# A change to a kernel

A Trainium2 kernel in raw Bass. Each change is traced through the code before it is run; then its result is given, and at the end why.

## The inputs

From the reference program:

~~~python
kernel_name = 'mk_decoder_postln_d4_seqx_r4_c4b520'
~~~

The reference program's inputs, by name, type and shape:

~~~text
x: float32 [8, 256, 256]
ctx_1024: float32 [8, 77, 256]
L0_attn_qkv_w: float32 [256, 768]
L0_attn_qkv_b: float32 [768]
L0_attn_w1_write: float32 [256, 64]
L0_attn_w2_write: float32 [256, 64]
L0_attn_w1_read: float32 [256, 64]
L0_attn_w2_read: float32 [256, 64]
L0_attn_kv_geo_w: float32 [256, 512]
L0_attn_out_w: float32 [256, 256]
L0_attn_out_b: float32 [256]
L0_attn_kv_gate: float32 []
L0_attn_mem_scale: float32 [16]
L0_attn_decay_logits: float32 [16]
L0_xattn_ln1_w: float32 [256]
L0_xattn_ln1_b: float32 [256]
L0_xattn_ln2_w: float32 [256]
L0_xattn_ln2_b: float32 [256]
L0_xattn_Wq: float32 [256, 1024]
L0_xattn_Wkv: float32 [256, 2048]
L0_xattn_Wo: float32 [1024, 256]
L0_ffn_router_w: float32 [256, 8]
L0_ffn_w1: float32 [8, 256, 256]
L0_ffn_w2: float32 [8, 256, 256]
L0_ffn_shared_gate_up: float32 [256, 512]
L0_ffn_shared_down: float32 [256, 256]
L0_ffn_shared_gate_w: float32 [256, 1]
L1_attn_Wq: float32 [256, 256]
L1_attn_bq: float32 [256]
L1_attn_Wk: float32 [256, 256]
L1_attn_bk: float32 [256]
L1_attn_Wv: float32 [256, 256]
L1_attn_bv: float32 [256]
L1_xattn_ln1_g: float32 [256]
L1_xattn_ln1_b: float32 [256]
L1_xattn_ln2_g: float32 [256]
L1_xattn_ln2_b: float32 [256]
L1_xattn_Wq: float32 [256, 1024]
L1_xattn_Wkv: float32 [256, 2048]
L1_xattn_Wo: float32 [1024, 256]
L1_ffn_expert_sel: float32 [16, 256]
L1_ffn_keys: float32 [16, 256, 64]
L1_ffn_values: float32 [16, 64, 256]
L1_ffn_route_scale: float32 [1]
L2_attn_Wq_w: float32 [256, 256]
L2_attn_Wq_b: float32 [256]
L2_attn_Wk_w: float32 [256, 256]
L2_attn_Wk_b: float32 [256]
L2_attn_Wv_w: float32 [256, 256]
L2_attn_Wv_b: float32 [256]
L2_attn_Wo_w: float32 [256, 256]
L2_attn_Wo_b: float32 [256]
L2_xattn_Wq: float32 [256, 256]
L2_xattn_bq: float32 [256]
L2_xattn_Wk: float32 [256, 256]
L2_xattn_bk: float32 [256]
L2_xattn_Wv: float32 [256, 256]
L2_xattn_bv: float32 [256]
L2_xattn_Wp: float32 [256, 256]
L2_xattn_bp: float32 [256]
L2_ffn_rhs: float32 [256, 256]
L3_attn_W_in: float32 [1024, 256]
L3_attn_b_in: float32 [1024]
L3_attn_W_gate: float32 [512, 256]
L3_attn_b_gate: float32 [512]
L3_attn_W_out: float32 [256, 512]
L3_attn_b_out: float32 [256]
L3_attn_A_log: float32 [512, 16]
L3_attn_B_mat: float32 [512, 16]
L3_attn_C_mat: float32 [512, 16]
L3_attn_D_vec: float32 [512]
L3_xattn_Wq: float32 [256, 256]
L3_xattn_bq: float32 [256]
L3_xattn_Wk: float32 [256, 256]
L3_xattn_bk: float32 [256]
L3_xattn_Wv: float32 [256, 256]
L3_xattn_bv: float32 [256]
L3_xattn_Wo: float32 [256, 256]
L3_xattn_bo: float32 [256]
L3_ffn_gate_w: float32 [256, 8]
L3_ffn_w1: float32 [8, 256, 1024]
L3_ffn_w2: float32 [8, 1024, 256]
~~~

## The kernel

This version passes the check below. Parts that the changes do not touch are left out, as marked.

~~~python
from collections import namedtuple
from contextlib import ExitStack
import numpy as np
import concourse.bass as bass
from concourse import mybir
F32 = mybir.dt.float32
BF16 = mybir.dt.bfloat16
I32 = mybir.dt.int32
U32 = mybir.dt.uint32
ALU = mybir.AluOpType
ACT = mybir.ActivationFunctionType
AX = mybir.AxisListType
P = 128
B = 8
T = 256
D = 256
C = D // P
TT = T // P
N = B * T
H = 16
HU = 4
HT = P // 16
LW = P // H
CTX = 77
EPS = 1e-5
MASKED = -1e30
# ... lines 27 to 32 stand in the diff
XK = CTX + T
VA64 = XD + 1
INT8_MAX = 127.0
ROUND = 1.5 * 2.0 ** 23
CAP = 320
E3 = 8
F3 = 1024
ZERO_ROW = E3 * CAP
_PI = [0, 0, 0, 1, 1, 2]
_PJ = [1, 2, 3, 2, 3, 3]
_WI = [2, 3, 1, 0, 2, 0]
_WJ = [3, 1, 2, 3, 0, 1]
def columns(parts):
    at, out = 0, {}
    for name, n in parts:
        out[name] = (at, n)
        at += n
    return out
CONST = columns([("ident", 128), ("causal", 128), ("causal_t", 128), ("block", 128), ("tri", 128), ("ones", 128),
                 ("steps", 256), ("past", 256), ("iota", 16), ("neg_half", 16), ("half", 64), ("row", 1),
                 ("head", HT), ("line_head", H), ("even", 1), ("odd", 1)])
_XATT = [("wq", C * XI), ("wkv", C * 2 * XI), ("wo", (XI // P) * D),
         ("ctx_w", D), ("ctx_b", D), ("lat_w", D), ("lat_b", D)]
_MHA = [("wq", C * D), ("wk", C * D), ("wv", C * D), ("wo", C * D), ("bq", C), ("bk", C), ("bv", D), ("bo", D),
        ("bk_even", C), ("bk_odd", C)]
PACK = [
    columns([("wq", C * D), ("bq", C), ("nat", C * 1024), ("nat_b", 512), ("write1", C * 192), ("write2", C * 192),
# ... lines 60 to 75 left out
def part(image, table, name, chunks=None):
    at, n = table[name]
    v = image[:, at:at + n]
    return v.rearrange("p (c n) -> p c n", c=chunks) if chunks else v
def tail_dve(nc, S, dve, meanwhile=None):
    for tt in range(TT):
        nc.vector.bn_stats(S.bst[:, tt, :], S.ysb[:, tt, :])
    dve.drain()
    for tt in range(TT):
        last = nc.vector.bn_aggr(S.mv[:, tt, :], S.bst[:, tt, :])
    last.then_inc(S.ln_stat, 1)
# ... lines 87 to 92 left out
    for tt in range(TT):
        last = nc.vector.tensor_scalar(S.yn[:, tt, :], S.ysb[:, tt, :], S.mv[:, tt, 0:1], S.rstd[:, tt:tt + 1],
                                       ALU.subtract, ALU.mult)
    last.then_inc(S.yn_ready_pe, 1)
    dve.drain().then_inc(S.yn_ready_pool, 1)
def pool_rstd(nc, S, pool):
    pool.wait_ge(S.ln_stat, 1)
    pool.sem_inc(S.ln_stat, -1)
    nc.gpsimd.tensor_scalar(S.rstd[:], S.mv[:, :, 1], EPS, None, ALU.add)
    pool.drain()
    nc.gpsimd.tensor_tensor(S.rstd[:], S.rstd[:], part(S.const, CONST, "neg_half")[:, 0:TT], ALU.pow)\
        .then_inc(S.ln_rstd, 1)
def tail_pool(nc, S, pool, b):
# ... lines 106 to 108 left out
    nc.gpsimd.tensor_copy(S.x_nat[:, bass.ds(b * TT, TT), :], S.yn[:]).then_inc(S.yn_free, 1)
def tail_pe(nc, S, pe, slot):
# ... lines 111 to 113 left out
        for tt in range(TT):
            last = nc.tensor.transpose(S.O[:, slot, (c * TT + tt) * P:(c * TT + tt + 1) * P],
                                       S.yn[:, tt, c * P:(c + 1) * P], S.ident)
    last.then_inc(S.yt_full, 1)
def tail_act(nc, S, act, slot, b):
    act.wait_ge(S.yt_full, 1)
    act.sem_inc(S.yt_full, -1)
    act.sem_inc(S.yn_free, 1)
    nc.scalar.activation(S.x_t[:, :, bass.ds(b * T, T)],
                         S.O[:, slot, :].rearrange("p (c t) -> p c t", c=C), ACT.Copy).then_inc(S.o_free[slot], 1)
def pool_residual(nc, S, pool, b, bias=None):
# ... lines 125 to 130 left out
        for tt in range(TT):
            last = nc.gpsimd.tensor_tensor(S.xres[:, tt, :], S.x_nat[:, bass.ds(b * TT + tt, 1), :].rearrange("p a d -> p (a d)"), bias, ALU.add)
        last.then_inc(S.xres_ready, 1)
def dve_output(nc, S, dve, slot, meanwhile=None):
    dve.wait_ge(S.y_full, 1)
    dve.sem_inc(S.y_full, -1)
# ... lines 137 to 142 left out
def sync_x(nc, S, sp, b):
    sp.wait_ge(S.xc_free, 1)
    sp.sem_inc(S.xc_free, -1)
    sp.dma_start(S.xc[:, :, 1:1 + T], S.x_t[:, :, bass.ds(b * T, T)]).then_inc(S.xc_ready, 16)
def prefetch(nc, S, sp, k):
    if k < len(PACK):
        n = sum(w for _, w in PACK[k].values())
        sp.dma_start(S.arena[k % 2][:, 0:n], S.packs[k]).then_inc(S.weights_ready[k], 16)
def pe_units(nc, S, pe, n_units, scores, transposes, product, o_slot, beside, before=()):
    for u in range(n_units + 1):
        if 1 <= u < n_units - 1:
            if u + 1 in before:
                before[u + 1]()
            scores(u + 1).then_inc(S.s_full, 1)
# ... lines 157 to 202 left out
def attention16(nc, S, k, scale, mask=None, cross=False, out=True, geometry=False):
    W, TB = S.arena[k % 2], PACK[k]
# ... lines 205 to 216 left out
    with ExitStack() as ctx:
        def sb(name, shape, dt=F32):
            return ctx.enter_context(nc.sbuf_tensor(f"{name}_{k}", shape, dt))
# ... lines 220 to 223 left out
        prob_t = sb("prob_t", [P, 2, 2, TT, HU // 2, P])
        neg_max = sb("neg_max", [P, 2, 4])
        rec = sb("rec", [P, 2, 4])
        attn = sb("attn", [P, TT, D])
        attn_t = sb("attn_t", [P, TT, C, P])
# ... lines 229 to 245 left out
        block = ctx.enter_context(nc.Block())
# ... lines 247 to 258 left out
        def _(pe):
            wq = part(W, TB, "wq", C)
# ... lines 261 to 264 left out
            def transposed(dst, w, x):
                for t in range(C):
                    for c in range(C):
                        last = nc.tensor.matmul(dst[:, t * T:t * T + x.shape[2]], w[:, c, t * P:(t + 1) * P], x[:, c, :],
                                                start=(c == 0), stop=(c == C - 1))
                return last
# ... lines 271 to 274 left out
            def scores(u):
# ... lines 276 to 304 left out
            def product(u):
# ... lines 306 to 316 left out
            def queries():
                if not geometry:
                    pe.wait_ge(S.xc_ready, 32 if cross else 16)
                    pe.sem_inc(S.xc_ready, -(32 if cross else 16))
                pe.wait_ge(S.r_free[0], 1)
                pe.sem_inc(S.r_free[0], -1)
                transposed(S.R[:, 0, :], wq, S.xc[:, :, 1:1 + T]).then_inc(S.q_full, 1)
            def keys(t):
# ... lines 325 to 327 left out
                wk = part(W, TB, "wk", C)
# ... lines 329 to 332 left out
            def values():
                pe.wait_ge(S.t_free[0], 1)
                pe.sem_inc(S.t_free[0], -1)
                wv = part(W, TB, "wv", C)
# ... lines 337 to 485 left out
            def exps(u):
                n = len(key_range(units[u][0])) * kn
                for t in range(HU):
                    last = nc.scalar.activation(prob[:, u % 2, t * n:(t + 1) * n], S.R[:, u % 2, t * n:(t + 1) * n], ACT.Exp,
                                                bias=neg_max[:, u % 2, t:t + 1])
                return last
# ... lines 492 to 643 left out
            def keys():
                dve.wait_ge(S.k_full, 1)
                dve.sem_inc(S.k_full, -1)
                nc.vector.scalar_tensor_tensor(
                    k_own[:, 0, :, :], S.R[:, 1, 0:key_tiles * kn].unsqueeze(1).to_broadcast([P, HT, key_tiles * kn]),
                    part(W, TB, "bk")[:, 0:1], own, ALU.add, ALU.mult).then_inc(S.r_free[1], 1)
# ... lines 650 to 802 left out
def settle(engine, mark, total):
    engine.wait_ge(mark, total)
    engine.sem_inc(mark, -total)
def cross16(nc, S, k, scale):
    W, TB, M = S.arena[k % 2], PACK[k], S.marks
    used = sum(n for _, n in TB.values())
    NK = B * CTX
    with ExitStack() as ctx:
        def sb(name, shape, dt=F32):
            return ctx.enter_context(nc.sbuf_tensor(f"{name}_{k}", shape, dt))
        v2 = W[:, used:used + B * H * 32].rearrange("p (b h m) -> p b h m", b=B, h=H)
        k_pad = W[:, used + B * H * 32:used + B * H * 32 + 4 * NK].rearrange("p (c n) -> p c n", c=4)
        prob_t = sb("prob_t", [P, C, 4, 2, T])
        k_nat = prob_t[:, 0, :, :, :].rearrange("p j s q -> p (j s q)")[:, 0:2 * NK].rearrange("p (t n) -> p t n", t=C)
        q_pad = sb("q_pad", [P, 3, 4, T])
        neg_max = sb("neg_max", [P, TT, H])
        neg_t = sb("neg_t", [H, T])
        rec = sb("rec", [P, C * T])
        attn_t = sb("attn_t", [P, 2, C, T])
        xres = sb("xres_own", [P, 2, TT, D])
        ones2 = sb("ones2", [P, 2, 32])
        bq_s = sb("bq_s", [P, C])
        S_q, S_y, S_num, S_den = S.T[:, 0, :], S.T[:, 1, :], S.O[:, 0, :], S.O[:, 1, :]
        def bank(j):
            return S.R[:, j // 2, j % 2 * BANK:(j % 2 + 1) * BANK]
        block = ctx.enter_context(nc.Block())
        @block.sync
        def _(sp):
            def queries(b):
                sp.wait_ge(M.q_sb, b + 1)
                sp.dma_start(q_pad[0:112, b % 3, 1:4:2, :], q_pad[16:128, b % 3, 0:4:2, :]).then_inc(M.q_dma, 16)
# ... lines 834 to 861 left out
            def keys(t):
                for at, n in ((0, BANK), (BANK, NK - BANK)):
                    for c in range(C):
                        last = nc.tensor.matmul(S.R[:, t, at:at + n], wk[:, c, t * P:(t + 1) * P],
                                                S.ctx_t[:, c, at:at + n], start=(c == 0), stop=(c == C - 1))
                last.then_inc(M.k_full, 1)
# ... lines 868 to 893 left out
            def maxima_transposed(b):
                pe.wait_ge(M.max_done, 2 * b + 2)
                pe.wait_ge(M.q_sb, min(b + 2, B))
                for qt in range(TT):
                    last = nc.tensor.transpose(S_q[0:H, qt * P:(qt + 1) * P], neg_max[:, qt, :], S.ident)
                last.then_inc(M.neg_full, 1)
# ... lines 900 to 986 left out
            def queries(b):
                act.wait_ge(M.q_full, b + 1)
                for t in range(C):
                    last = nc.scalar.activation(q_pad[:, b % 3, 2 * t, :], S_q[:, t * T:(t + 1) * T], ACT.Identity,
                                                bias=bq_s[:, t:t + 1], scale=scale)
                last.then_inc(M.q_sb, 1)
            def exps(b, t):
                act.wait_ge(M.st_full, 2 * b + t + 1)
                nc.scalar.activation(prob_t[0:CTX, t, :, :, :].rearrange("p j s q -> p (j s q)"),
                                     S.R[0:CTX, :, :].rearrange("p a n -> p (a n)"), ACT.Exp).then_inc(M.exp_done, 1)
            def maxima(b):
                act.wait_ge(M.neg_full, b + 1)
                nc.scalar.activation(neg_t[:], S_q[0:H, 0:T], ACT.Copy).then_inc(M.neg_sb, 1)
            def transposed(b):
                act.wait_ge(M.yt_full, b + 1)
                nc.scalar.activation(S.x_t[:, :, b * T:(b + 1) * T], S_y.rearrange("p (c t) -> p c t", c=C), ACT.Copy)\
                    .then_inc(M.xt_done, 1)
# ... lines 1004 to 1029 left out
            def maxima(b, qt):
                dve.wait_ge(M.s_full, 2 * b + qt + 1)
                nc.vector.tensor_reduce(neg_max[:, qt, :].rearrange("p (j c) -> p j c", j=4),
                                        S.R[:].rearrange("p a (e n) -> p (a e) n", e=2)[:, :, 0:4 * CTX]
                                        .rearrange("p j (c n) -> p j c n", c=4), AX.X, ALU.max, negate=True)\
                    .then_inc(M.max_done, 1)
            def quotient(b):
                dve.wait_ge(M.pv_full, b + 1)
                nc.vector.reciprocal(rec[:], S_den)
                dve.drain()
                nc.vector.tensor_tensor(attn_t[:, b % 2, :, :].rearrange("p c t -> p (c t)"), S_num, rec[:], ALU.mult)\
                    .then_inc(M.attn_ready, 1)
# ... lines 1042 to 1052 left out
            def normalised(b):
                dve.wait_ge(M.rstd_ready, b + 1)
                for tt in range(TT):
                    last = nc.vector.tensor_scalar(S.x_nat[:, b * TT + tt, :], S.ysb[:, tt, :], S.mv[:, tt, 0:1],
                                                   S.rstd[:, tt:tt + 1], ALU.subtract, ALU.mult)
                last.then_inc(M.yn_ready, 1)
            dve.wait_ge(S.weights_ready[k], 16)
            nc.vector.tensor_scalar(bq_s[:], part(W, TB, "bq"), scale, None, ALU.mult).then_inc(M.setup, 1)
# ... lines 1061 to 1093 left out
            def residual(b):
                for tt in range(TT):
                    last = nc.gpsimd.tensor_tensor(xres[:, b % 2, tt, :], S.x_nat[:, b * TT + tt, :], bo, ALU.add)
                last.then_inc(M.xres_ready, 1)
# ... lines 1098 to 1105 left out
                nc.gpsimd.tensor_tensor(S.rstd[:], S.rstd[:], part(S.const, CONST, "neg_half")[:, 0:TT], ALU.pow)\
# ... lines 1107 to 1110 left out
def causal16(nc, S, k, scale):
    W, TB, M = S.arena[k % 2], PACK[k], S.marks
    used = sum(n for _, n in TB.values())
    with ExitStack() as ctx:
        def sb(name, shape, dt=F32):
            return ctx.enter_context(nc.sbuf_tensor(f"{name}_{k}", shape, dt))
        q_pad = W[:, used:used + 3 * 4 * T].rearrange("p (b c n) -> p b c n", b=3, c=4)
        k_pad = W[:, used + 12 * T:used + 24 * T].rearrange("p (b c n) -> p b c n", b=3, c=4)
        prob_t = sb("prob_t", [P, 3, 4 * BANK])
        v2 = sb("v2", [P, 2, TT, H, 32])
        k_nat = sb("k_nat", [P, C, T])
        neg_max = sb("neg_max", [P, TT, H])
        neg_t = sb("neg_t", [H, T])
        rec = sb("rec", [P, C * T])
        attn_t = sb("attn_t", [P, 2, C, T])
        xres = sb("xres_own", [P, 2, TT, D])
        ones2 = sb("ones2", [P, 2, 32])
        bq_s = sb("bq_s", [P, C])
        S_q, S_y, S_num, S_den = S.T[:, 0, :], S.T[:, 1, :], S.O[:, 0, :], S.O[:, 1, :]
        def bank(j):
            return S.R[:, j // 2, j % 2 * BANK:(j % 2 + 1) * BANK]
# ... lines 1132 to 1135 left out
        block = ctx.enter_context(nc.Block())
        @block.sync
        def _(sp):
            def keys(b):
                sp.wait_ge(M.k_sb, b + 1)
                sp.dma_start(k_pad[0:112, b % 3, 1:4:2, :], k_nat[16:128, :, :]).then_inc(M.k_dma, 16)
            def queries(b):
                sp.wait_ge(M.q_sb, b + 1)
                sp.dma_start(q_pad[0:112, b % 3, 1:4:2, :], q_pad[16:128, b % 3, 0:4:2, :]).then_inc(M.q_dma, 16)
# ... lines 1145 to 1158 left out
        def _(pe):
            wq, wk, wv, wo = (part(W, TB, name, C) for name in ("wq", "wk", "wv", "wo"))
            causal, causal_t = S.masks[:, 0, :], S.masks[:, 2, :]
            def queries(b, t):
# ... lines 1163 to 1177 left out
            def values(b):
# ... lines 1179 to 1185 left out
            def scores(b, f):
# ... lines 1187 to 1204 left out
                for j in range(4):
                    last = nc.tensor.matmul(bank(j).rearrange("p (m n) -> p m n", m=m)[:, :, n - P:n], S.ident_b,
                                            causal.unsqueeze(1).to_broadcast([P, m, P]), start=False, stop=True,
                                            skip_group_check=True)
                last.then_inc(M.s_full, 1)
            def maxima_transposed(b):
# ... lines 1211 to 1218 left out
            def scores_t(b, f):
# ... lines 1220 to 1227 left out
                for i, c in enumerate(range(4) if f == 2 else (2 * f, 2 * f + 1)):
                    for j in range(4):
                        nc.tensor.matmul(bank(j)[:, i * n:(i + 1) * n], k_pad[32 * j:32 * j + 17, b % 3, c, kt * P:(kt + 1) * P],
                                         q_pad[32 * j:32 * j + 17, b % 3, c, kt * P:T], start=(i == 0), stop=False,
                                         skip_group_check=True)
                m = BANK // n
                for j in range(4):
                    last = nc.tensor.matmul(bank(j).rearrange("p (m n) -> p m n", m=m)[:, :, 0:P], S.ident_b,
                                            causal_t.unsqueeze(1).to_broadcast([P, m, P]), start=False, stop=True,
                                            skip_group_check=True)
                last.then_inc(M.st_full, 1)
            def product(b, t, kt):
# ... lines 1240 to 1247 left out
                at = slice(t * T + kt * P, (t + 1) * T)
# ... lines 1249 to 1258 left out
            def output(b):
# ... lines 1260 to 1331 left out
        def _(act):
            bk_even, bk_odd = part(W, TB, "bk_even"), part(W, TB, "bk_odd")
            even, odd = part(S.const, CONST, "even"), part(S.const, CONST, "odd")
            def keys(b):
# ... lines 1336 to 1340 left out
                for t in range(C):
                    last = nc.scalar.activation(k_pad[:, b % 3, 2 * t, :], S_q[:, t * T:(t + 1) * T], ACT.Identity,
                                                bias=bk_even[:, t:t + 1], scale=even)
                last.then_inc(M.k_sb, 1)
            def queries(b):
                act.wait_ge(M.q_full, b + 1)
                for t in range(C):
                    last = nc.scalar.activation(q_pad[:, b % 3, 2 * t, :], S_q[:, t * T:(t + 1) * T], ACT.Identity,
                                                bias=bq_s[:, t:t + 1], scale=scale)
                last.then_inc(M.q_sb, 1)
            def exps(b, f):
                act.wait_ge(M.st_full, 3 * b + f + 1)
                nc.scalar.activation(prob_t[:, f, :], S.R[:].rearrange("p a n -> p (a n)"), ACT.Exp).then_inc(M.exp_done, 1)
            def maxima(b):
                act.wait_ge(M.neg_full, b + 1)
                nc.scalar.activation(neg_t[:], S_y[0:H, 0:T], ACT.Copy).then_inc(M.neg_sb, 1)
            def transposed(b):
                act.wait_ge(M.yt_full, b + 1)
                nc.scalar.activation(S.x_t[:, :, b * T:(b + 1) * T], S_y.rearrange("p (c t) -> p c t", c=C), ACT.Copy)\
                    .then_inc(M.xt_done, 1)
            act.wait_ge(S.weights_ready[k], 16)
            act.wait_ge(M.setup, 1)
# ... lines 1363 to 1386 left out
        def _(dve):
            bv = part(W, TB, "bv").rearrange("p (g m) -> p g m", m=32)
            def maxima(b, f):
                dve.wait_ge(M.s_full, 3 * b + f + 1)
                n = P if f == 0 else T
                neg = neg_max[:, min(f, 1), :].rearrange("p (j c) -> p j c", j=4)
                nc.vector.tensor_reduce(neg if f == 0 else neg[:, :, 2 * f - 2:2 * f],
                                        S.R[:].rearrange("p a (e c n) -> p (a e) c n", e=2, n=n), AX.X, ALU.max, negate=True)\
                    .then_inc(M.max_done, 1)
            def values(b):
                dve.wait_ge(M.v_full, b + 1)
# ... lines 1398 to 1403 left out
                last.then_inc(M.v_sb, 1)
            def quotient(b):
                dve.wait_ge(M.pv_full, b + 1)
                nc.vector.reciprocal(rec[:], S_den)
                dve.drain()
                nc.vector.tensor_tensor(attn_t[:, b % 2, :, :].rearrange("p c t -> p (c t)"), S_num, rec[:], ALU.mult)\
                    .then_inc(M.attn_ready, 1)
            def residual(b):
                dve.wait_ge(M.y_full, b + 1)
                dve.wait_ge(M.xres_ready, b + 1)
                nc.vector.tensor_tensor(S.ysb[:], S_y.rearrange("p (t d) -> p t d", t=TT), xres[:, b % 2, :, :], ALU.add)\
                    .then_inc(M.y_read, 1)
# ... lines 1416 to 1421 left out
                last.then_inc(M.ln_stat, 1)
            def normalised(b):
                dve.wait_ge(M.rstd_ready, b + 1)
                for tt in range(TT):
                    last = nc.vector.tensor_scalar(S.x_nat[:, b * TT + tt, :], S.ysb[:, tt, :], S.mv[:, tt, 0:1],
                                                   S.rstd[:, tt:tt + 1], ALU.subtract, ALU.mult)
                last.then_inc(M.yn_ready, 1)
            dve.wait_ge(S.weights_ready[k], 16)
            nc.vector.tensor_scalar(bq_s[:], part(W, TB, "bq"), scale, None, ALU.mult).then_inc(M.setup, 1)
# ... lines 1431 to 1435 left out
            for i in range(B + 4):
# ... lines 1437 to 1440 left out
                if 0 <= i - 2 < B:
                    quotient(i - 2)
                if i < B:
                    values(i)
                    maxima(i, 1)
                    maxima(i, 2)
                if 0 <= i - 3 < B:
                    residual(i - 3)
            settle(dve, M.v_full, B)
            settle(dve, M.s_full, 3 * B)
            settle(dve, M.pv_full, B)
            settle(dve, M.y_full, B)
            settle(dve, M.xres_ready, B)
            settle(dve, M.rstd_ready, B)
        @block.gpsimd
        def _(pool):
            bo = part(W, TB, "bo")
            def residual(b):
                for tt in range(TT):
                    last = nc.gpsimd.tensor_tensor(xres[:, b % 2, tt, :], S.x_nat[:, b * TT + tt, :], bo, ALU.add)
                last.then_inc(M.xres_ready, 1)
            nc.gpsimd.memset(k_pad[96:128, :, 1:4:2, :], 1.0)
            pool.drain().then_inc(M.pads, 1)
            pool.wait_ge(S.weights_ready[k], 16)
            residual(0)
            residual(1)
            for b in range(B):
                pool.wait_ge(M.ln_stat, b + 1)
                nc.gpsimd.tensor_scalar(S.rstd[:], S.mv[:, :, 1], EPS, None, ALU.add)
                pool.drain()
                nc.gpsimd.tensor_tensor(S.rstd[:], S.rstd[:], part(S.const, CONST, "neg_half")[:, 0:TT], ALU.pow)\
                    .then_inc(M.rstd_ready, 1)
# ... lines 1473 to 1478 stand in the diff
    units = [(qt, hp) for qt in range(TT) for hp in range(HP)]
    NU = len(units)
    LATENTS = 4
    KC = [(0, P, CTX), (1, P, CTX + P), (2, CTX, 0)]
    LC = [(t, min(P, B * CTX - t * P)) for t in range(-(-B * CTX // P))]
    def o_slot(u):
        return u % 2
    with ExitStack() as ctx:
        def sb(name, shape, dt=F32):
            return ctx.enter_context(nc.sbuf_tensor(f"{name}_{k}", shape, dt))
        ctx_n = sb("ctx_n", [P, len(LC), D])
        ctx_nt = sb("ctx_nt", [P, C, B * CTX])
        cst = sb("cst", [P, len(LC), 6])
        cmv = sb("cmv", [P, len(LC), 2])
        crs = sb("crs", [P, len(LC)])
        lat = sb("lat", [P, TT, D])
        keys_in = sb("keys_in", [P, C, XK])
# ... lines 1496 to 1499 left out
        prob_t = sb("prob_t", [P, 2, 2, 3, P])
        neg_max = sb("neg_max", [P, 2, 2])
        rec = sb("rec", [P, 2, 2])
        attn = sb("attn", [P, TT, XI])
        attn_t = sb("attn_t", [P, XI // P, T])
        block = ctx.enter_context(nc.Block())
# ... lines 1506 to 1520 left out
        def _(pe):
            wq, wkv, wo = part(W, TB, "wq", C), part(W, TB, "wkv", C), part(W, TB, "wo", XI // P)
            pe.wait_ge(S.weights_ready[k], 16)
            def context():
                pe.wait_ge(S.ctx_norm_ready, 1)
                pe.sem_inc(S.ctx_norm_ready, -1)
                for t, n in LC:
# ... lines 1528 to 1531 left out
                    last.then_inc(S.yt_full, 1)
            def scores(u):
# ... lines 1534 to 1550 left out
            def product(u):
# ... lines 1552 to 1569 left out
            def queries(j):
# ... lines 1571 to 1579 left out
                last.then_inc(S.q_full, 1)
# ... lines 1581 to 1583 left out
            def keys(first):
                for j in range(first, first + 2):
# ... lines 1586 to 1591 left out
                    last.then_inc(S.k_full, 1)
            def values():
                for kc, n, first in KC:
# ... lines 1595 to 1600 left out
                    last.then_inc(S.v_full, 1)
# ... lines 1602 to 1614 left out
            def output():
# ... lines 1616 to 1658 left out
        def _(act):
            act.wait_ge(S.weights_ready[k], 16)
            def exps(u):
                for i in range(2):
                    last = nc.scalar.activation(prob[:, u % 2, i, :], S.R[:, u % 2, i * BANK:i * BANK + XK], ACT.Exp,
                                                bias=neg_max[:, u % 2, i:i + 1])
                return last
# ... lines 1666 to 1713 left out
        def _(dve):
# ... lines 1715 to 1750 left out
            def queries(j):
                dve.wait_ge(S.q_full, 1)
                dve.sem_inc(S.q_full, -1)
                nc.vector.tensor_scalar(q_t[:, 4 * j:4 * j + 4, :].rearrange("p i t -> p (i t)"), S.R[:, j, :],
                                        XD ** -0.5, None, ALU.mult).then_inc(S.r_free[j], 1)
            def values():
# ... lines 1757 to 1762 left out
            def output(b, meanwhile=None):
# ... lines 1764 to 1809 left out
            nc.gpsimd.tensor_tensor(crs[:], crs[:], part(S.const, CONST, "neg_half")[:, 0:len(LC)], ALU.pow).then_inc(S.ctx_rstd, 1)
# ... lines 1811 to 1818 left out
    for tt in range(B * TT):
# ... lines 1820 to 1825 left out
    for tt in range(NT):
        nc.vector.max(top[:, tt, :], prob[:, tt, :])
    dve.drain()
    for tt in range(NT):
# ... lines 1830 to 1845 left out
def moe_silu(nc, S, k):
    W, TB = S.arena[k % 2], PACK[k]
    E, FC, NT = 8, 2, B * TT
    with ExitStack() as ctx:
        def sb(name, shape, dt=F32):
            return ctx.enter_context(nc.sbuf_tensor(f"{name}_{k}", shape, dt))
# ... lines 1852 to 1863 left out
        block = ctx.enter_context(nc.Block())
        @block.sync
        def _(sp):
            prefetch(nc, S, sp, k + 1)
# ... lines 1868 to 2006 left out
        def _(pool):
            with pool.Fori(0, B) as b:
                tail_pool(nc, S, pool, b)
def moe_relu(nc, S, k):
    W, TB = S.arena[k % 2], PACK[k]
    E, EH, CHOSEN, NT = 16, 64, 4, B * TT
    HC = E * EH // P
    with ExitStack() as ctx:
        def sb(name, shape, dt=F32):
            return ctx.enter_context(nc.sbuf_tensor(f"{name}_{k}", shape, dt))
# ... lines 2017 to 2025 left out
        block = ctx.enter_context(nc.Block())
        @block.sync
        def _(sp):
            sync_x(nc, S, sp, 0)
            prefetch(nc, S, sp, k + 1)
            with sp.Fori(1, B) as b:
                sync_x(nc, S, sp, b)
            sp.wait_ge(S.xc_free, 1)
# ... lines 2034 to 2142 left out
        def _(pool):
            with pool.Fori(0, B) as b:
                tail_pool(nc, S, pool, b)
def int8_product(nc, S, k):
    W, TB = S.arena[k % 2], PACK[k]
    with ExitStack() as ctx:
        def sb(name, shape, dt=F32):
            return ctx.enter_context(nc.sbuf_tensor(f"{name}_{k}", shape, dt))
# ... lines 2151 to 2160 left out
        block = ctx.enter_context(nc.Block())
        @block.sync
        def _(sp):
            prefetch(nc, S, sp, k + 1)
# ... lines 2165 to 2262 left out
        def _(pool):
            with pool.Fori(0, B) as b:
                tail_pool(nc, S, pool, b)
def selective_scan(nc, S, k):
    W, TB = S.arena[k % 2], PACK[k]
# ... lines 2268 to 2272 left out
        def sb(name, shape, dt=F32):
            return ctx.enter_context(nc.sbuf_tensor(f"{name}_{k}", shape, dt))
# ... lines 2275 to 2283 left out
        block = ctx.enter_context(nc.Block())
# ... lines 2285 to 2440 left out
def moe_capacity(nc, S, k, out):
    W, TB = S.arena[k % 2], PACK[k]
# ... lines 2443 to 2450 left out
        def sb(name, shape, dt=F32):
            return ctx.enter_context(nc.sbuf_tensor(f"{name}_{k}", shape, dt))
# ... lines 2453 to 2470 left out
        bst = sb("bst", [P, NT, 6])
        mv = sb("mv", [P, NT, 2])
        rstd = sb("rstd", [P, NT])
# ... lines 2474 to 2480 left out
        block = ctx.enter_context(nc.Block())
# ... lines 2482 to 2750 left out
            nc.gpsimd.tensor_tensor(rstd[:], rstd[:], part(S.const, CONST, "neg_half"), ALU.pow).then_inc(S.ln_rstd, 1)
class Shared:
    pass
def decoder(nc, dram, layers=range(12)):
    with ExitStack() as ctx:
        S = Shared()
        def sb(name, shape, dt=F32):
            return ctx.enter_context(nc.sbuf_tensor(name, shape, dt))
        def sem(name):
            return ctx.enter_context(nc.semaphore(name))
        def sems(name, n=2):
            return [sem(f"{name}{i}") for i in range(n)]
        S.s_full = sem("s_full")
        S.max_ready = sem("max_ready")
        S.p_ready = sem("p_ready")
        S.t_full = sem("t_full")
        S.t_full_act = sem("t_full_act")
        S.pt_ready = sem("pt_ready")
        S.o_full = sem("o_full")
        S.q_full = sem("q_full")
        S.k_full = sem("k_full")
        S.k_full_act = sem("k_full_act")
        S.v_full = sem("v_full")
        S.v_full_act = sem("v_full_act")
        S.h_full = sem("h_full")
        S.h_full_up = sem("h_full_up")
        S.y_full = sem("y_full")
        S.at_full = sem("at_full")
        S.yt_full = sem("yt_full")
        S.ln_stat = sem("ln_stat")
        S.ln_rstd = sem("ln_rstd")
        S.yn_ready_pe = sem("yn_ready_pe")
        S.yn_ready_pool = sem("yn_ready_pool")
        S.yn_free = sem("yn_free")
        S.x_ready = sem("x_ready")
        S.xres_ready = sem("xres_ready")
        S.xres_free = sem("xres_free")
        S.xc_ready = sem("xc_ready")
        S.xc_free = sem("xc_free")
        S.setup_act = sem("setup_act")
        S.setup_dve = sem("setup_dve")
        S.nat_full = sem("nat_full")
        S.nat_full_act = sem("nat_full_act")
        S.line_ready = sem("line_ready")
        S.lt_full = sem("lt_full")
        S.inc_full = sem("inc_full")
        S.k_nat_ready = sem("k_nat_ready")
        S.lr_full = sem("lr_full")
        S.lines_sb = sem("lines_sb")
        S.inc_free = sem("inc_free")
        S.inc_ready = sem("inc_ready")
        S.mem_ready = sem("mem_ready")
        S.gate_exp = sem("gate_exp")
        S.norm_sum = sem("norm_sum")
        S.norm_root = sem("norm_root")
        S.ctx_ready = sem("ctx_ready")
        S.ctx_stat = sem("ctx_stat")
        S.ctx_rstd = sem("ctx_rstd")
        S.ctx_norm_ready = sem("ctx_norm_ready")
        S.ctx_nt_ready = sem("ctx_nt_ready")
        S.lat_ready = sem("lat_ready")
        S.lat_t_ready = sem("lat_t_ready")
        S.k_sb = sem("k_sb")
        S.hid_free = sem("hid_free")
        S.h_ready = sem("h_ready")
        S.sg_ready = sem("sg_ready")
        S.sh_ready = sem("sh_ready")
        S.scan_w = sem("scan_w")
        S.scan_w_pe = sem("scan_w_pe")
        S.scan_w_act = sem("scan_w_act")
        S.scan_w_pool = sem("scan_w_pool")
        S.scan_w_free = sem("scan_w_free")
        S.diag_ready = sem("diag_ready")
        S.state_ready = sem("state_ready")
# ... lines 2825 to 2847 left out
        S.weights_ready = sems("weights_ready", len(PACK))
        S.marks = Marks(*[sem(f"a_{name}") for name in Marks._fields])
        loaded = ctx.enter_context(nc.semaphore("loaded"))
        set_up = ctx.enter_context(nc.semaphore("set_up"))
# ... lines 2852 to 2869 left out
        S.O = ctx.enter_context(nc.psum_tensor("O", [P, 2, BANK], F32))
        S.packs = [dram[f"pack{i}"] for i in range(len(PACK))]
        S.ctx_dram, S.scan_dram, S.w1_dram, S.w2_dram = dram["ctx"], dram["scan"], dram["w1"], dram["w2"]
        S.xe_dram = nc.dram_tensor("slots_in", (E3 * CAP + N, D), F32, kind="Internal").ap()
        S.ye_dram = nc.dram_tensor("slots_out", (E3 * CAP + 1, D), F32, kind="Internal").ap()
        with nc.Block() as block:
            @block.sync
            def _(sp):
                sp.dma_start(S.x_t[:], dram["x_t"].rearrange("(c p) n -> p c n", p=P)).then_inc(loaded, 16)
                sp.dma_start(S.const[:], dram["const"]).then_inc(loaded, 16)
                prefetch(nc, S, sp, layers[0])
                sp.dma_start(S.x_nat[:], dram["x"].rearrange("(t p) d -> p t d", p=P)).then_inc(S.x_ready, 16)
# ... lines 2882 to 2885 left out
                sp.sem_inc(S.xc_free, 1)
                sp.sem_inc(S.xres_free, 1)
                sp.sem_inc(S.yn_free, 2)
                sp.wait_ge(loaded, 32)
                if layers[0] != 0:
                    sp.wait_ge(S.x_ready, 32)
            @block.vector
            def _(dve):
                nc.vector.memset(S.xc[:], 0.0).then_inc(set_up, 1)
                dve.wait_ge(loaded, 32)
                nc.vector.tensor_copy(S.masks[:, 0, :], part(S.const, CONST, "causal"))
                nc.vector.tensor_copy(S.masks[:, 1, :], part(S.const, CONST, "block"))
                nc.vector.tensor_copy(S.masks[:, 2, :], part(S.const, CONST, "causal_t"))
                nc.vector.tensor_copy(S.ident_b, S.ident)
                dve.drain().then_inc(set_up, 1)
        build = [
# ... lines 2902 to 2908 stand in the diff
            lambda k: cross16(nc, S, k, DH16 ** -0.5),
            lambda k: int8_product(nc, S, k),
            lambda k: selective_scan(nc, S, k),
            lambda k: cross16(nc, S, k, DH16 ** -0.5),
            lambda k: moe_capacity(nc, S, k, dram["out"]),
        ]
        for k in layers:
            build[k](k)
        if layers[-1] != 11:
            with nc.Block() as block:
                @block.sync
                def _(sp):
                    sp.dma_start(dram["out"].rearrange("(t p) d -> p t d", p=P), S.x_nat[:]).then_inc(loaded, 16)
                    sp.wait_ge(loaded, 48)
def pack_inputs(i):
    f = np.float32
    def mat(w):
        w = np.asarray(w)
        return w.reshape(-1, P, w.shape[1]).transpose(1, 0, 2).reshape(P, -1)
    def cols(v):
        return np.asarray(v).reshape(C, P).T
    def rep(v):
        v = np.asarray(v).reshape(1, -1)
        return np.broadcast_to(v, (P, v.shape[1]))
    def lines(w, order):
        return np.asarray(w).reshape(D, H, 4)[:, :, order].reshape(D, 96)
    even = np.arange(P)[:, None] // DH16 % 2 == 0
    def mha(wq, bq, wk, bk, wv, bv, wo=None, bo=None):
        none = np.zeros((D, D), f)
        return [mat(wq), mat(wk), mat(wv), mat(none if wo is None else wo), cols(bq), cols(bk), rep(bv),
# ... lines 2939 to 2982 left out
    const = cat(np.eye(P), np.where(j <= p, 0, MASKED), np.where(p <= j, 0, MASKED), np.where(p // 64 == j // 64, 0, MASKED),
# ... lines 2984 to 3001 left out
~~~

## The check

Each version is built for the chip and then run in the instruction-level simulator with its race detector on. The run must end, and the outputs must be finite and agree with the reference within bounds. A version can fail by a data race, a semaphore race, a deadlock, NaN or inf, wrong values, a read of memory that it has not written, or a refusal by the build. The simulator fills memory that was never written with NaN and refuses most reads of bytes that still belong to an earlier tile. The race detector takes semaphore waits and drains, with what follows from them, as order. Queue order serves between TensorE's matmuls and transposes, except in the row-tile case below; on another engine it does not order a compute instruction's write after an earlier compute instruction's read, whatever the distance. It also counts as data races, when nothing orders them, two engines on one PSUM bank and 32-partition quadrant, reads included; two matmuls from different row tiles of one tiling mode into one bank and quadrant; and two Pool instructions in which different Q7 cores both read or both write the same 16 partitions, the cores being counted from each operand's start partition. A wait on an engine's compute instruction covers its earlier compute instructions. Most reads of SBUF or PSUM bytes last written under another tensor's name are refused, padding included.

## Change 1, to the kernel above

~~~diff
--- before.py
+++ after.py
@@ -27,6 +27,7 @@
 BANK = 512
 W_COLS = 9984
 DH16 = D // H
+HB = 64
 VA16 = DH16 + 1
 XD = 64
 XI = H * XD
@@ -1473,6 +1474,332 @@
                 if b + 2 < B:
                     residual(b + 2)
             settle(pool, M.ln_stat, B)
+def block16(nc, S, k, scale):
+    W, TB, M = S.arena[k % 2], PACK[k], S.marks
+    used = sum(n for _, n in TB.values())
+    with ExitStack() as ctx:
+        def sb(name, shape, dt=F32):
+            return ctx.enter_context(nc.sbuf_tensor(f"{name}_{k}", shape, dt))
+        q_pad = W[:, used:used + 3 * 4 * T].rearrange("p (b c n) -> p b c n", b=3, c=4)
+        k_pad = W[:, used + 12 * T:used + 24 * T].rearrange("p (b c n) -> p b c n", b=3, c=4)
+        prob_t = sb("prob_t", [P, 4, TT, 4, HB])
+        v2 = sb("v2", [P, 3, TT, H, 32])
+        k_nat = sb("k_nat", [P, C, T])
+        neg_max = sb("neg_max", [P, TT, H])
+        neg_t = sb("neg_t", [H, T])
+        rec = sb("rec", [P, 2, T])
+        attn_t = sb("attn_t", [P, 2, C, T])
+        ones2 = sb("ones2", [P, 2, 32])
+        bq_s = sb("bq_s", [P, C])
+        S_q, S_y = S.T[:, 0, :], S.T[:, 1, :]
+        def bank(j):
+            return S.R[:, j // 2, j % 2 * BANK:(j % 2 + 1) * BANK]
+        block = ctx.enter_context(nc.Block())
+        @block.sync
+        def _(sp):
+            def keys(b):
+                sp.wait_ge(M.k_sb, b + 1)
+                sp.dma_start(k_pad[0:112, b % 3, 1:4:2, :], k_nat[16:128, :, :]).then_inc(M.k_dma, 16)
+            def queries(b):
+                sp.wait_ge(M.q_sb, b + 1)
+                sp.dma_start(q_pad[0:112, b % 3, 1:4:2, :], q_pad[16:128, b % 3, 0:4:2, :]).then_inc(M.q_dma, 16)
+            sp.wait_ge(M.pads, 1)
+            keys(0)
+            queries(0)
+            prefetch(nc, S, sp, k + 1)
+            for i in range(B + 1):
+                if i >= 1:
+                    sp.wait_ge(M.neg_sb, i)
+                    sp.wait_ge(M.q_dma, 16 * i)
+                    sp.dma_start(q_pad[16:128:32, (i - 1) % 3, :, :], neg_t[:]).then_inc(M.neg_dma, 16)
+                if i + 1 < B:
+                    keys(i + 1)
+                    queries(i + 1)
+            settle(sp, M.pads, 1)
+        @block.tensor
+        def _(pe):
+            wq, wk, wv = (part(W, TB, name, C) for name in ("wq", "wk", "wv"))
+            def queries(b):
+                pe.wait_ge(M.k_sb, b + 1)
+                for t in range(C):
+                    for c in range(C):
+                        last = nc.tensor.matmul(S_q[:, t * T:(t + 1) * T], wq[:, c, t * P:(t + 1) * P],
+                                                S.x_t[:, c, b * T:(b + 1) * T], start=(c == 0), stop=(c == C - 1))
+                last.then_inc(M.q_full, 1)
+            def keys(b):
+                if b >= 1:
+                    pe.wait_ge(M.q_sb, b)
+                for t in range(C):
+                    for c in range(C):
+                        last = nc.tensor.matmul(S_q[:, t * T:(t + 1) * T], wk[:, c, t * P:(t + 1) * P],
+                                                S.x_t[:, c, b * T:(b + 1) * T], start=(c == 0), stop=(c == C - 1))
+                last.then_inc(M.k_full, 1)
+            def values(b):
+                if b >= 1:
+                    pe.wait_ge(M.neg_sb, b)
+                for tt in range(TT):
+                    for c in range(C):
+                        last = nc.tensor.matmul(S_y[:, tt * D:(tt + 1) * D], S.x_t[:, c, b * T + tt * P:b * T + (tt + 1) * P],
+                                                wv[:, c, :], start=(c == 0), stop=(c == C - 1))
+                last.then_inc(M.v_full, 1)
+            def scores(b):
+                pe.wait_ge(M.q_dma, 16 * (b + 1))
+                pe.wait_ge(M.k_dma, 16 * (b + 1))
+                if b == 1:
+                    pe.wait_ge(M.max_done, 1)
+                elif b > 1:
+                    pe.wait_ge(M.exp_done, b - 1)
+                for qt in range(TT):
+                    for c in range(4):
+                        for blk in range(2):
+                            at = slice(qt * P + blk * HB, qt * P + (blk + 1) * HB)
+                            for j in range(4):
+                                last = nc.tensor.matmul(bank(j)[blk * HB:(blk + 1) * HB, (qt * 4 + c) * HB:(qt * 4 + c + 1) * HB],
+                                                        q_pad[32 * j:32 * j + 16, b % 3, c, at],
+                                                        k_pad[32 * j:32 * j + 16, b % 3, c, at], start=True, stop=True)
+                last.then_inc(M.s_full, 1)
+            def scores_t(b):
+                pe.wait_ge(M.neg_dma, 16 * (b + 1))
+                if b + 1 < B:
+                    pe.wait_ge(M.max_done, b + 2)
+                else:
+                    pe.wait_ge(M.exp_done, b)
+                for qt in range(TT):
+                    for c in range(4):
+                        for blk in range(2):
+                            at = slice(qt * P + blk * HB, qt * P + (blk + 1) * HB)
+                            for j in range(4):
+                                last = nc.tensor.matmul(bank(j)[blk * HB:(blk + 1) * HB, (qt * 4 + c) * HB:(qt * 4 + c + 1) * HB],
+                                                        k_pad[32 * j:32 * j + 17, b % 3, c, at],
+                                                        q_pad[32 * j:32 * j + 17, b % 3, c, at], start=True, stop=True)
+                last.then_inc(M.st_full, 1)
+            def maxima_transposed(b):
+                pe.wait_ge(M.max_done, b + 1)
+                if b >= 4:
+                    pe.wait_ge(M.xt_done, b - 3)
+                elif b == 3:
+                    pe.wait_ge(M.y_read, 1)
+                else:
+                    pe.wait_ge(M.v_sb, b + 1)
+                for qt in range(TT):
+                    last = nc.tensor.transpose(S_y[0:H, qt * P:(qt + 1) * P], neg_max[:, qt, :], S.ident)
+                last.then_inc(M.neg_full, 1)
+            def product(b):
+                pe.wait_ge(M.exp_done, b + 1)
+                pe.wait_ge(M.v_sb, b + 1)
+                if b >= 1:
+                    pe.wait_ge(M.attn_ready, b)
+                for t in range(C):
+                    for qt in range(TT):
+                        at = (t * TT + qt) * HB
+                        for s in range(2):
+                            for blk in range(2):
+                                keys_of = slice(blk * HB, (blk + 1) * HB)
+                                for j in range(4):
+                                    nc.tensor.matmul(S.O[32 * j:32 * j + 32, blk, at:at + HB],
+                                                     v2[keys_of, b % 3, qt, 8 * t + 2 * j + s, :],
+                                                     prob_t[keys_of, j, qt, 2 * t + s, :], start=(s == 0), stop=(s == 1),
+                                                     skip_group_check=True)
+                for t in range(C):
+                    for qt in range(TT):
+                        at = T + (t * TT + qt) * HB
+                        for s in range(2):
+                            for blk in range(2):
+                                keys_of = slice(blk * HB, (blk + 1) * HB)
+                                for j in range(4):
+                                    last = nc.tensor.matmul(S.O[32 * j:32 * j + 32, blk, at:at + HB], ones2[keys_of, s, :],
+                                                            prob_t[keys_of, j, qt, 2 * t + s, :], start=(s == 0), stop=(s == 1),
+                                                            skip_group_check=True)
+                last.then_inc(M.pv_full, 1)
+            def output(b):
+                pe.wait_ge(M.attn_ready, b + 1)
+                if b + 3 < B:
+                    pe.wait_ge(M.v_sb, b + 4)
+                else:
+                    pe.wait_ge(M.neg_sb, B)
+                    pe.wait_ge(M.xt_done, b - 1)
+                for tt in range(TT):
+                    for t in range(C):
+                        last = nc.tensor.transpose(S_y[:, (tt * C + t) * P:(tt * C + t + 1) * P],
+                                                   attn_t[:, b % 2, t, tt * P:(tt + 1) * P], S.ident)
+                last.then_inc(M.y_full, 1)
+            def transposed(b):
+                pe.wait_ge(M.yn_ready, b + 1)
+                if b + 1 < B:
+                    pe.wait_ge(M.y_read, b + 2)
+                else:
+                    pe.wait_ge(M.xt_done, b)
+                for c in range(C):
+                    for tt in range(TT):
+                        last = nc.tensor.transpose(S_y[:, (c * TT + tt) * P:(c * TT + tt + 1) * P],
+                                                   S.x_nat[:, b * TT + tt, c * P:(c + 1) * P], S.ident)
+                last.then_inc(M.yt_full, 1)
+            pe.wait_ge(S.weights_ready[k], 16)
+            keys(0)
+            queries(0)
+            keys(1)
+            for i in range(B + 4):
+                if i < B:
+                    scores(i)
+                    values(i)
+                if i + 1 < B:
+                    queries(i + 1)
+                if 0 <= i - 3 < B:
+                    output(i - 3)
+                if 0 <= i - 2 < B:
+                    product(i - 2)
+                if 0 <= i - 4 < B:
+                    transposed(i - 4)
+                if 0 <= i - 1 < B:
+                    scores_t(i - 1)
+                if i + 2 < B:
+                    keys(i + 2)
+                if i < B:
+                    maxima_transposed(i)
+            settle(pe, M.k_sb, B)
+            settle(pe, M.k_dma, 16 * B)
+            settle(pe, M.v_sb, B)
+            settle(pe, M.q_sb, B)
+            settle(pe, M.q_dma, 16 * B)
+            settle(pe, M.max_done, B)
+            settle(pe, M.neg_sb, B)
+            settle(pe, M.neg_dma, 16 * B)
+            settle(pe, M.exp_done, B)
+            settle(pe, M.attn_ready, B)
+            settle(pe, M.y_read, B)
+            settle(pe, M.yn_ready, B)
+            settle(pe, M.xt_done, B)
+        @block.scalar
+        def _(act):
+            bk_even, bk_odd = part(W, TB, "bk_even"), part(W, TB, "bk_odd")
+            even, odd = part(S.const, CONST, "even"), part(S.const, CONST, "odd")
+            def keys(b):
+                act.wait_ge(M.k_full, b + 1)
+                if b >= 1:
+                    act.wait_ge(M.k_dma, 16 * b)
+                for t in range(C):
+                    nc.scalar.activation(k_nat[:, t, :], S_q[:, t * T:(t + 1) * T], ACT.Identity, bias=bk_odd[:, t:t + 1], scale=odd)
+                for t in range(C):
+                    last = nc.scalar.activation(k_pad[:, b % 3, 2 * t, :], S_q[:, t * T:(t + 1) * T], ACT.Identity,
+                                                bias=bk_even[:, t:t + 1], scale=even)
+                last.then_inc(M.k_sb, 1)
+            def queries(b):
+                act.wait_ge(M.q_full, b + 1)
+                for t in range(C):
+                    last = nc.scalar.activation(q_pad[:, b % 3, 2 * t, :], S_q[:, t * T:(t + 1) * T], ACT.Identity,
+                                                bias=bq_s[:, t:t + 1], scale=scale)
+                last.then_inc(M.q_sb, 1)
+            def exps(b):
+                act.wait_ge(M.st_full, b + 1)
+                nc.scalar.activation(prob_t[:].rearrange("p j t c q -> p (j t c q)"), S.R[:].rearrange("p a n -> p (a n)"), ACT.Exp)\
+                    .then_inc(M.exp_done, 1)
+            def maxima(b):
+                act.wait_ge(M.neg_full, b + 1)
+                nc.scalar.activation(neg_t[:], S_y[0:H, 0:T], ACT.Copy).then_inc(M.neg_sb, 1)
+            def transposed(b):
+                act.wait_ge(M.yt_full, b + 1)
+                nc.scalar.activation(S.x_t[:, :, b * T:(b + 1) * T], S_y.rearrange("p (c t) -> p c t", c=C), ACT.Copy)\
+                    .then_inc(M.xt_done, 1)
+            act.wait_ge(S.weights_ready[k], 16)
+            act.wait_ge(M.setup, 1)
+            keys(0)
+            queries(0)
+            for i in range(B + 4):
+                if 0 <= i - 1 < B:
+                    maxima(i - 1)
+                if i + 1 < B:
+                    keys(i + 1)
+                    queries(i + 1)
+                if 0 <= i - 4 < B:
+                    transposed(i - 4)
+                if 0 <= i - 1 < B:
+                    exps(i - 1)
+            settle(act, M.setup, 1)
+            settle(act, M.q_full, B)
+            settle(act, M.k_full, B)
+            settle(act, M.st_full, B)
+            settle(act, M.neg_full, B)
+            settle(act, M.yt_full, B)
+        @block.vector
+        def _(dve):
+            bv = part(W, TB, "bv").rearrange("p (g m) -> p g m", m=32)
+            def maxima(b):
+                dve.wait_ge(M.s_full, b + 1)
+                for qt in range(TT):
+                    last = nc.vector.tensor_reduce(neg_max[:, qt, :].rearrange("p (j c) -> p j c", j=4),
+                                                   S.R[:].rearrange("p a (e t n) -> p (a e) t n", e=2, t=TT)[:, :, qt, :]
+                                                   .rearrange("p j (c n) -> p j c n", c=4), AX.X, ALU.max, negate=True)
+                last.then_inc(M.max_done, 1)
+            def values(b):
+                dve.wait_ge(M.v_full, b + 1)
+                for s in range(2):
+                    for tt in range(TT):
+                        last = nc.vector.tensor_tensor(
+                            v2[:, b % 3, tt, s:H:2, 16 * s:16 * s + 16],
+                            S_y.rearrange("p (t g m) -> p t g m", t=TT, m=32)[:, tt, :, 16 * s:16 * s + 16],
+                            bv[:, :, 16 * s:16 * s + 16], ALU.add)
+                last.then_inc(M.v_sb, 1)
+            def quotient(b):
+                dve.wait_ge(M.pv_full, b + 1)
+                nc.vector.reciprocal(rec[:], S.O[:, :, T:2 * T])
+                dve.drain()
+                for blk in range(2):
+                    last = nc.vector.tensor_tensor(attn_t[:, b % 2, :, :].rearrange("p c (q e n) -> p (c q) e n", q=TT, e=2)[:, :, blk, :],
+                                                   S.O[:, blk, 0:T].rearrange("p (g n) -> p g n", n=HB),
+                                                   rec[:, blk, :].rearrange("p (g n) -> p g n", n=HB), ALU.mult)
+                last.then_inc(M.attn_ready, 1)
+            def residual(b):
+                dve.wait_ge(M.y_full, b + 1)
+                dve.drain()
+                nc.vector.tensor_tensor(S.ysb[:], S_y.rearrange("p (t d) -> p t d", t=TT), S.x_nat[:, b * TT:(b + 1) * TT, :], ALU.add)\
+                    .then_inc(M.y_read, 1)
+                dve.drain()
+                for tt in range(TT):
+                    nc.vector.bn_stats(S.bst[:, tt, :], S.ysb[:, tt, :])
+                dve.drain()
+                for tt in range(TT):
+                    last = nc.vector.bn_aggr(S.mv[:, tt, :], S.bst[:, tt, :])
+                last.then_inc(M.ln_stat, 1)
+            def normalised(b):
+                dve.wait_ge(M.rstd_ready, b + 1)
+                for tt in range(TT):
+                    last = nc.vector.tensor_scalar(S.x_nat[:, b * TT + tt, :], S.ysb[:, tt, :], S.mv[:, tt, 0:1],
+                                                   S.rstd[:, tt:tt + 1], ALU.subtract, ALU.mult)
+                last.then_inc(M.yn_ready, 1)
+            dve.wait_ge(S.weights_ready[k], 16)
+            nc.vector.tensor_scalar(bq_s[:], part(W, TB, "bq"), scale, None, ALU.mult).then_inc(M.setup, 1)
+            nc.vector.memset(ones2[:], 0.0)
+            nc.vector.memset(v2[:], 0.0)
+            dve.drain()
+            for s in range(2):
+                nc.vector.memset(ones2[:, s, 16 * s:16 * s + 16], 1.0)
+            for i in range(B + 4):
+                if 0 <= i - 4 < B:
+                    normalised(i - 4)
+                if i < B:
+                    maxima(i)
+                    values(i)
+                if 0 <= i - 3 < B:
+                    residual(i - 3)
+                if 0 <= i - 2 < B:
+                    quotient(i - 2)
+            settle(dve, M.v_full, B)
+            settle(dve, M.s_full, B)
+            settle(dve, M.pv_full, B)
+            settle(dve, M.y_full, B)
+            settle(dve, M.rstd_ready, B)
+        @block.gpsimd
+        def _(pool):
+            nc.gpsimd.memset(k_pad[96:128, :, 1:4:2, :], 1.0)
+            pool.drain().then_inc(M.pads, 1)
+            pool.wait_ge(S.weights_ready[k], 16)
+            for b in range(B):
+                pool.wait_ge(M.ln_stat, b + 1)
+                nc.gpsimd.tensor_scalar(S.rstd[:], S.mv[:, :, 1], EPS, None, ALU.add)
+                pool.drain()
+                nc.gpsimd.tensor_tensor(S.rstd[:], S.rstd[:], part(S.const, CONST, "neg_half")[:, 0:TT], ALU.pow)\
+                    .then_inc(M.rstd_ready, 1)
+            settle(pool, M.ln_stat, B)
 def perceiver(nc, S, k):
     W, TB = S.arena[k % 2], PACK[k]
     HP = H // 2
@@ -2902,7 +3229,7 @@
             lambda k: attention16(nc, S, k, DH16 ** -0.5, mask="causal", geometry=True),
             lambda k: perceiver(nc, S, k),
             lambda k: moe_silu(nc, S, k),
-            lambda k: attention16(nc, S, k, DH16 ** -0.5, mask="block", out=False),
+            lambda k: block16(nc, S, k, DH16 ** -0.5),
             lambda k: perceiver(nc, S, k),
             lambda k: moe_relu(nc, S, k),
             lambda k: causal16(nc, S, k, D ** -0.5),
~~~

### Trace

1. The diff, hunk by hunk.
   - `HB = 64` is a new constant.
   - `block16` is new. It puts q_pad and k_pad in the arena tail. Its SBUF tensors are prob_t, v2 (3 slots), k_nat, neg_max, neg_t, rec, attn_t (2 slots), ones2 and bq_s. In PSUM it uses S.R (four banks), S.T (S_q, S_y) and S.O (two banks). It counts on `S.marks`.
   - In `build`, index 3 becomes `block16` in place of `attention16(mask="block", out=False)`.

2. Space. `_MHA` sums to 4·512+2+2+256+256+2+2 = 2568 columns. Adding 24·256 = 6144 gives 8712, under `W_COLS` 9984. The printed lines do not show that pack 3 is `_MHA`; `mha(..., wo=None, bo=None)` and the old `out=False` call fit it. The named tensors total about 30 KB per partition, against about 46 KB in `causal16`. This fits.

3. Layout. Head 8t+2j+s sits at rows 32j, chunk c = 2t+s. `scores` writes bank j, columns (qt·4+c)·64, partitions blk·64. Partition blk·64+q is the query inside qt, so the reduction gives neg_max[q, qt, 4j+c]. Transposed, neg_t row 4j+c goes to `q_pad[16:128:32]`, which is 4 rows by 4 chunks, in the same order. `scores_t` multiplies row 16 of q_pad by row 16 of k_pad. For odd chunks, row 112 of k_pad is the memset 1.0. The other ones come from the bk_even/bk_odd biases, whose packing is left out. `product` reads prob_t[j, qt, 2t+s] and v2 head 8t+2j+s. `values` puts parity s at columns 16s, so O row 32j+16s+m is the right feature. The quotient maps g = (t, qt) and blk into attn_t. `output` places (tt, t) at tt·256+t·128, matching the `p (t d)` view. Block masking comes from pairing only equal `at` slices. The values agree.

4. Do row tiles meet in one PSUM bank? In `scores`, rows 32j write only bank(j). In `product`, `keys_of` is row tile 0 or 64, and the output is `S.O[..., blk, ...]`, one bank each. The four j are different column quadrants. That is the separation the Trainium skill asks for, since different row tiles must not share a bank.

5. Do the accumulation flags destroy a sum? The Trainium skill says first_mm clears the whole bank over the written quadrants. For quadrant j of bank blk, s=0 (start) is followed directly by s=1 there; the matmuls between go to other quadrants or the other bank. A later start clears bits of finished sums, not their data. All 512 columns of each R and O bank get written before they are read.

6. S_y ordering on PE. In trip i the users are values(i), output(i-3), transposed(i-4), maxima_transposed(i).
   - values(i) waits neg_sb i, the read of the previous trip's last user.
   - output(i-3) waits v_sb i+1. At i=8, b=5, it waits neg_sb 8 and xt_done 4, which is transposed(3), from trip 7.
   - transposed(b) waits y_read b+2, the output just before it. At b=7 it waits xt_done 7.
   - maxima_transposed waits v_sb for i≤2, y_read 1 at i=3, and xt_done i-3 from i=4.
   
   Every predecessor's reader is waited for.

7. S_q alternates k0 q0 k1 q1. `queries` waits k_sb b+1 and `keys` waits q_sb b. On S.R the order is s0, s1, st0, s2, st1: scores(1) waits max_done 1, scores(b) waits exp_done b-1, scores_t(b) waits max_done b+2, and scores_t(7) waits exp_done 7. S.O is guarded by attn_ready b.

8. Is single-buffered prob_t overwritten early? exps(b+1) waits st_full b+2 from scores_t(b+1) in PE trip b+2, issued after product(b) in that trip. A wait covers earlier instructions, so it is ordered. v2 slot reuse: values(i) follows quotient(i-3), which waited on pv_full of product(i-3). attn_t reuse: quotient(i-2) follows residual(i-4), which waited on y_full.

9. k_pad slot reuse, the tightest. act keys(b) waits k_full from PE keys(b) in trip b-2, issued after scores_t(b-3) in that same trip. The keys DMA waits k_sb, so the odd chunks follow too. q_pad: queries(b) on PE is in trip b-1, later still. neg_t: maxima(b) waits neg_full from trip b, after scores_t(b-1) waited for neg_dma 16b. k_nat: act waits k_dma 16b.

10. Can DMA counts mix? The Trainium skill warns that two DMAs on one semaphore can meet a wait with partial counts. SP waits q_dma 16i with queries(i) perhaps in flight. But queries(i) is issued after q_sb i+1, which follows PE scores(i-1) having waited q_dma 16i; so queries(i-1) is already complete. For k_dma, act waits 16b before keys(b) can go out. For neg_dma, scores_t(b) precedes maxima_transposed(b+1).

11. VectorE reuse. rec is rewritten after pv_full b+1, and product(b) itself waited attn_ready b. ysb, mv and bst are rewritten after the drains in `residual`; normalised(i-4) comes before residual(i-3) with `dve.drain()` between. Pool writes rstd after ln_stat, which follows normalised(b-1). `memset(v2)` is drained before values. PE reads ones2 after v_sb.

12. Deadlock, trip i. DVE runs normalised(i-4), maxima(i), values(i), residual(i-3), quotient(i-2); PE runs output(i-3) before product(i-2), which agrees. scores(i) needs exps(i-2), act trip i-1. PE queries(i+1) needs act keys(i+1), after maxima(i-1), whose neg_full came in PE trip i-1. act transposed(i-4) needs PE transposed, needing y_read i-2 from DVE trip i. SP trip i needs neg_sb i, then keys(i+1). scores_t(i-1) needs that neg_dma. The first trips leave out the later stages and the last trip is transposed(7) at i=11. No cycle appears.

13. Settling. k_sb, q_sb, q_dma and neg_sb are also awaited by SP; PE subtracts after waits on k_dma, q_dma and neg_dma, which SP issued after those waits. k_dma's waits on act precede k_sb 8. Every mark incremented is settled once with its total; xres_ready is unused. The removed layer's xc, r_free and o_free handshakes are partly left out; the same successor already follows an `attention16` at index 0.

14. Operands. VectorE has at most one PSUM input each time. Pool touches only SBUF. Tiles start at multiples of 32 rows and 32 or 64 columns. `(c q)` merges, strides 256 and 128.

15. Weighing. No fault was found. The riskiest new access is the single prob_t under a two-trip lag, closed by product(i-2) being issued before scores_t(i-1), whose `st_full` exps awaits. What stays open is the unseen pack 3 table and the builder's view of 64-row by 32-column tiles. The forecast is a pass.

Verdict before the run: it passes the check (chance of passing: 83 in 100).

### Result

The version passed the check. It also gave the right result on a Trainium2 chip.

## Why change 1 passed

A near version failed with a data race:

~~~text
RaceCondition: Single-core race (core 0)
WRITE(ysb) without proper synchronization with prior op READ(ysb) which is DVE instruction #2261, but this WRITE is only synchronized with DVE instructions through #2260.
Prior Instruction I-7059 : DVE TensorScalarPtr wait:S[a_rstd_ready]>=5 out=[dt.float32@x_nat_set+2048:[[4096, 128], [1, 256]]] in=[dt.float32@ysb_set:[[512, 128], [1, 256]], dt.float32@mv_set:[[4, 128], [1, 1]], dt.float32@rstd_set:[[2, 128], [1, 1]]] op0=AluOpType.subtract reverse0=False op1=AluOpType.mult reverse1=False apply_transpose=False is_tensor_scalar_addr=False is_scalar_tensor_tensor=False is_tensor_tensor_scan=False negate_second_output=False 
[cut]
~~~

From that version to this one:

~~~diff
--- before.py
+++ after.py
@@ -1751,4 +1751,5 @@
             def residual(b):
                 dve.wait_ge(M.y_full, b + 1)
+                dve.drain()
                 nc.vector.tensor_tensor(S.ysb[:], S_y.rearrange("p (t d) -> p t d", t=TT), S.x_nat[:, b * TT:(b + 1) * TT, :], ALU.add)\
                     .then_inc(M.y_read, 1)
~~~

The place where it could most easily have broken is `S.ysb` on the Vector engine. In trip i, `normalised(i - 4)` reads `S.ysb`, then `residual(i - 3)` overwrites it. Both are Vector instructions, and the checker's stated rule is that queue order there does not order a write after an earlier read.

Between the two calls stand `maxima(i)` and `values(i)` while i < B. `residual` also has its own `dve.wait_ge(M.y_full, b + 1)`. PE raises `y_full` in `output`, which waits on `attn_ready` and, while i < B, on the `v_sb` of `values(i)`, which follows the read and so covers it. From trip 8 on it waits on `neg_sb` and `xt_done` in place of `v_sb`, and none of its waits reaches `normalised(i - 4)`.

The near version lacked only the `dve.drain()` after that wait. Its message names the pair: a write of ysb against DVE instruction #2261, while the write was synchronized only through #2260. The prior instruction is the subtract-and-multiply of `normalised`, waiting `S[a_rstd_ready]>=5`, so b = 4, in trip 8. There `i < B` is false, so `maxima` and `values` drop out and the read stands directly before `residual(5)`. The wait on `y_full` reaches, through the `attn_ready` wait of `output(5)`, the end of `quotient(5)` in trip 7, which is the Vector instruction just before the read, and no further.

With the drain in place, the read is complete before the write. The deciding rule is the checker's ordering rule, shown by the message.

The trace in hindsight. The forecast was right. Step 11 decided it: "normalised(i-4) comes before residual(i-3) with `dve.drain()` between" is exactly the line the near version lacked. The trace gave it one clause and named prob_t as the riskiest access; the near run points to ysb instead.

The k_dma point of step 10 holds: `act.wait_ge(M.k_dma, 16 * b)` stands in act `keys`. 

Step 2 guessed the pack 3 table, and step 3 left the bias packing open; the pass settles that both fit, and that the builder took the 64-row tiles of step 15. Step 13's partly unseen handshakes are settled too.

To carry over. When one engine other than TensorE reuses a single buffer across pipeline stages, look for a drain or a wait covering the last read before the next write, and check the tail trips where the stages between drop out.
